# A change to a kernel

A Trainium2 kernel in raw Bass. Each change is traced through the code before it is run; then its result is given, and at the end why.

## The inputs

From the reference program:

~~~python
kernel_name = 'mk_vit_tower_d1_tok_img768_r4_8bcfc3'
~~~

The reference program's inputs, by name, type and shape:

~~~text
x: float32 [64, 3, 224, 224]
L0_tok_W: float32 [768, 192]
L0_tok_b: float32 [192]
L0_tok_pos_table: float32 [197, 192]
L0_tok_class_token: float32 [1, 1, 192]
L0_attn_w_qkv: float32 [576, 192]
L0_attn_b_qkv: float32 [576]
L0_attn_w_proj: float32 [192, 192]
L0_attn_b_proj: float32 [192]
L0_ffn_w1: float32 [192, 96]
L0_ffn_b1: float32 [96]
L0_ffn_w2: float32 [96, 8]
L0_ffn_b2: float32 [8]
L0_ffn_down_w: float32 [8, 192, 256]
L0_ffn_down_b: float32 [8, 256]
L0_ffn_up_w: float32 [8, 256, 192]
L0_ffn_gamma: float32 [192]
L0_ffn_beta: float32 [192]
~~~

## The kernel

This version passes the check below. Parts that the changes do not touch are left out, as marked.

~~~python
from contextlib import ExitStack
import numpy as np
import concourse.bass as bass
from concourse import mybir
F32 = mybir.dt.float32
BF16 = mybir.dt.bfloat16
F16 = mybir.dt.float16
I32 = mybir.dt.int32
U32 = mybir.dt.uint32
ALU = mybir.AluOpType
ACT = mybir.ActivationFunctionType
AXL = mybir.AxisListType
RMAX = bass.bass_isa.ReduceOp.max
B, C_IMG, HW, PATCH = 64, 3, 224, 16
D = 192
SIDE = HW // PATCH
SEQ = SIDE * SIDE + 1
# ... lines 18 to 22 left out
NG = SIDE // 2
ROWS = 2 * B
# ... lines 25 to 28 left out
LN_EPS = 1e-5
# ... lines 30 to 36 left out
NBLK = TOK // BLK
TAIL = TOK % 128
ZW = D + 4
TROWS = 256
REGION = (NBLK + 1) * BLK + TROWS
ZROWS = EXP * REGION + TROWS
YROWS = (NBLK + 1) * BLK
NTILES = 108
NOWHERE = 1 << 24
R = 6
LAG = 2
WSCALE = 64.0
COUPLES = B // 2
# ... lines 50 to 61 left out
def need(eng, sem, value):
    if isinstance(value, int) and value <= 0:
        return
    eng.wait_ge(sem, value)
def need_apart(eng, sem, value, tick):
    need(eng, sem, value)
    if not isinstance(value, int):
        eng.sem_inc(tick, 1)
def repeat(eng, n, body, first=1):
# ... lines 71 to 88 left out
def at(u):
# ... lines 90 to 129 left out
def turn_maxima(nc, p, bank, values, n, sem):
    nc.tensor.transpose(bank[0:n, 0:128], values, p.idf[:]).then_inc(sem, 1)
def spread_maxima(nc, p, bank, n, sem):
    nc.tensor.matmul(bank[:, 128:128 + n], p.ones3[0:n, :], p.diag[0:n, 0:n], start=True, stop=True).then_inc(sem, 1)
# ... lines 134 to 143 left out
class Program:
    def __init__(self, nc, ctx, ins, out):
        self.nc, self.ins, self.out = nc, ins, out
        self.ctx = ctx
        self.early, self.earlier = ExitStack(), []
        f = F32
        sb = self.sb
# ... lines 151 to 155 left out
        self.idf = sb("ident_f32", [128, 128], f)
# ... lines 157 to 162 left out
        self.diag = sb("maxima_diagonal", [3, 3], f)
# ... lines 164 to 166 left out
    def sb(self, name, shape, dt, ctx=None):
        return (ctx or self.ctx).enter_context(self.nc.sbuf_tensor(name, shape, dt))
    def ps(self, name, shape, dt, ctx):
        return ctx.enter_context(self.nc.psum_tensor(name, shape, dt))
    def sems(self, ctx, prefix, names):
        sems = [ctx.enter_context(self.nc.semaphore(f"{prefix}_{n}")) for n in names.split()]
        if ctx is self.early:
            self.earlier += sems
        return sems
    def far(self, ctx, name, shape, dt):
        return ctx.enter_context(self.nc.sbuf_tensor(name, shape, dt, side="right"))
# ... lines 178 to 182 left out
def embed(p):
    nc, I = p.nc, p.ins
    with ExitStack() as c:
# ... lines 186 to 189 left out
        bias = p.sb("tok_bias", [2 * NG, D], F32, c)
        xs = p.sb("x_patches", [ROWS, 2, KCH * 128], F32, c)
        xt = p.sb("x_transposed", [128, 2, KCH * ROWS], F32, c)
        st6 = p.sb("bn6", [ROWS, SIDE, 6], F32, c)
        mv = p.sb("mean_var", [ROWS, SIDE, 2], F32, c)
# ... lines 195 to 197 left out
        (w_in, tab_in, cls_in, id_s, tab_s, cls_s, tab_out, xs_ready, tp_done, xt_ready, mm_done, h_ready, st_done, ag_done,
         g_done, h_out, cls_out) = p.sems(
            p.early, "a", "w_in tab_in cls_in id_s tab_s cls_s tab_out xs_ready tp_done xt_ready mm_done h_ready st_done ag_done "
            "g_done h_out cls_out")
        x_in = p.sems(p.early, "a", "x_in0 x_in1")
        pos_in = p.sems(p.early, "a", "pos_in0 pos_in1")
        x = I["x"].rearrange("b c (g e r) w -> g c b e (r w)", g=NG, r=PATCH)
        h_dst = p.hD[:, 1:, :].rearrange("b (g e wp) d -> g b e (wp d)", g=NG, wp=SIDE)
        with nc.Block() as block:
# ... lines 207 to 231 left out
            def _(act):
                pos = I["L0_tok_pos_table"]
                act.dma_start(table, pos[1:, :].rearrange("(hp wp) d -> hp wp d", hp=SIDE)).then_inc(tab_in, 16)
                act.dma_start(bias[:], I["L0_tok_b"].rearrange("(o d) -> o d", o=1).broadcast_to([2 * NG, D])).then_inc(tab_in, 16)
                act.dma_start(w_tok[:], I["L0_tok_W"].rearrange("(k f) d -> f k d", f=128)).then_inc(w_in, 16)
# ... lines 237 to 250 left out
            def _(pool):
                pool.memset(p.idf[:], 0.0).then_inc(id_s, 1)
# ... lines 253 to 256 left out
                pool.tensor_copy(p.idb[:], p.idf[:]).then_inc(id_s, 1)
# ... lines 258 to 269 left out
            def _(pe):
# ... lines 271 to 285 left out
                pe.wait_ge(w_in, 16)
# ... lines 287 to 292 left out
            def _(dve):
# ... lines 294 to 298 left out
                for g in range(NG):
                    dve.wait_ge(pos_in[g % 2], 16 * (g // 2) + 16)
                    for w in range(SIDE):
# ... lines 302 to 309 left out
                        dve.bn_stats(st6[:, w, :], row).then_inc(st_done, 1)
# ... lines 311 to 313 left out
                    for w in range(SIDE):
                        dve.bn_aggr(mv[:, w, :], st6[:, w, :]).then_inc(ag_done, 1)
                    dve.wait_ge(ag_done, (g + 1) * SIDE)
                    dve.tensor_copy(p.mv[:, SIDE * g:SIDE * (g + 1), :], mv[:]).then_inc(g_done, 1)
def normalise(p):
    nc, I = p.nc, p.ins
    NT = NG * SIDE
    with ExitStack() as c:
# ... lines 322 to 341 left out
        (ld, chain, chain_a, red, w_t, w_ok, b_in, b_mv, y_ready, t_done, x_ready, cls_t,
         q_done, q_max, red2, eps_ok, max_ok, rows_ok, ones_ok, tick_t) = p.sems(
# ... lines 344 to 356 left out
        with nc.Block() as block:
# ... lines 358 to 370 left out
            def _(act):
                act.wait_ge(eps_ok, 1)
                act.activation(t1[:], p.mv[:, :, 1], ACT.Sqrt, bias=p.col(C_EPS, 0, ROWS)).then_inc(chain_a, 1)
                act.activation(cst[:, 10:11], cst[:, 7:8], ACT.Sqrt, bias=p.col(C_EPS)).then_inc(chain_a, 1)
                act.wait_ge(rows_ok, 1)
                for t in range(NG * SIDE // 2):
                    need(act, t_done, t - 1)
                    for u in range(2):
                        at = 2 * t + u
                        ins = act.activation(y[:, t % 2, u, :], p.h[:, at, :], ACT.Identity, scale=rstd[:, at:at + 1],
                                             bias=t0[:, at:at + 1])
# ... lines 382 to 387 left out
            def _(pe):
# ... lines 389 to 393 left out
                pw = pq[:].bitcast(BF16)
# ... lines 395 to 415 left out
                def channels(g, d):
# ... lines 417 to 419 left out
                    first, n = columns(g)
# ... lines 421 to 445 left out
            def _(dve):
# ... lines 447 to 505 left out
                pw = pq[:].bitcast(BF16)
# ... lines 507 to 519 left out
                def spread(g, w2):
# ... lines 521 to 523 left out
                    for dst, src, rows in ((x0, pa[b][:, 0:2, :], 128), (x1, pa[b][0:D1, 2:4, :], D1)):
                        first = 1 + 2 * SIDE * g + 4 * w2
# ... lines 526 to 569 left out
def attend_maxima(p):
    nc = p.nc
    with ExitStack() as c:
# ... lines 573 to 587 left out
        (qk_done, y_ready, used, l_ready, x_ready, s_ready, max_done, nb_ready, exp_done, zero, masks, l_int,
         tick_p) = p.sems(
            p.early, "c", "qk_done y_ready used l_ready x_ready s_ready max_done nb_ready exp_done zero masks l_int "
            "tick_p")
        kk_low = p.sems(p.early, "c", "kk_low0 kk_low1")
        kk_high = p.sems(p.early, "c", "kk_high0 kk_high1")
        saved = p.sems(p.early, "c", "saved0 saved1")
        vsaved = p.sems(p.early, "c", "vsaved0 vsaved1")
        with nc.Block() as block:
            @block.sync
            def _(sp):
                sp.wait_ge(masks, 5)
                def body(n, s, h, turn, last):
# ... lines 601 to 611 left out
                    sp.dma_start(p.vD[bass.ds(n, 1)].rearrange("o p x -> p (o x)"), vs[:, s]).then_inc(vsaved[s], 16)
# ... lines 613 to 617 left out
            def _(pool):
# ... lines 619 to 625 left out
                def integers(n, s, i, g):
# ... lines 627 to 630 left out
                    pool.tensor_scalar(qk[:, s, g], y[:, g % 2], p.col(C_MQ), None, ALU.subtract).then_inc(used, 1)
# ... lines 632 to 652 left out
                def values_second(n, s):
                    need_apart(pool, y_ready, 6 * n + 5, tick_p)
                    for m in range(2):
                        half = slice(64 * m, 64 * m + 64)
# ... lines 657 to 790 left out
            def _(act):
                alpha = act.alloc_register("alpha")
                act.reg_load(alpha, p.sc[0:1, C_ALPHA:C_ALPHA + 1].bitcast(I32))
                def body(n, s, h, turn, last):
                    for w in range(UNITS):
                        need(act, exp_done, units_back(n, w, 2))
                        act.wait_ge(nb_ready, (UNITS + 1) * n + w + 1 + lasts_before(ORDER_MAX, w + 1))
                        for k, to in places(ORDER_MAX[w]):
                            act.activation(gone[:, w % 2, k], ps[(turn + w) % 3][:, k, 0:SEQ], ACT.Exp, scale=alpha,
                                           bias=nb[:, s, to:to + 1],
                                           accum_out=p.lsum[:, bass.ds(n * TILES + to, 1)]).then_inc(exp_done, 1)
# ... lines 802 to 840 left out
def attend(p):
    nc = p.nc
    FIRST = 4
    over = p.earlier
    with ExitStack() as c0:
        turned = p.sb("shift_rows", [PARTS, COUPLES, 128], BF16, c0)
        spans = ((0, FIRST), (FIRST, COUPLES))
# ... lines 848 to 859 left out
        with ExitStack() as c:
# ... lines 861 to 867 left out
            chain, low, red, lnd, split, turn, out_a, out_v = p.sems(p.ctx, "d", "chain low red lnd split turn out_a out_v")
            at_first = p.sems(p.ctx, "d", "at_first_sp at_first_act")
            wide = parts[:, :, 0:72].rearrange("p n (a k x) -> p n a k x", a=4, k=3)
            half = parts[:, :, 72:108].rearrange("p n (a k x) -> p n a k x", a=4, k=3)
            with nc.Block() as block:
# ... lines 873 to 885 left out
                def _(act):
# ... lines 887 to 896 left out
                    for j in (1, 3):
                        act.wait_ge(turn, 8 * j + 8 + 2)
                        act.activation(turned[:, 8 * j:8 * j + 8], pt[j][:], ACT.Copy).then_inc(out_a, 1)
# ... lines 900 to 960 left out
        with ExitStack() as c:
# ... lines 962 to 972 left out
            (init_v, init_p, l_ready, s_ready, e_ready, p_dve, p_pool, o_done, o_out, o_abs, chain, red, placed, apart, tick_v,
             tick_p) = p.sems(
                p.ctx, "e", "init_v init_p l_ready s_ready e_ready p_dve p_pool o_done o_out o_abs chain red placed apart tick_v "
                "tick_p")
            qk_in = p.sems(p.ctx, "e", "qk_in0 qk_in1")
            v_in = p.sems(p.ctx, "e", "v_in0 v_in1")
# ... lines 979 to 992 left out
            with nc.Block() as block:
                @block.sync
                def _(sp):
                    def unfold(n):
                        sp.wait_ge(o_out, 3 * n + 3)
                        sp.dma_start(p.o1[0:D1, bass.ds((2 * n + 1) * SEQ, SEQ)],
                                     p.o1[D1:128, bass.ds(2 * n * SEQ, SEQ)]).then_inc(apart, 16)
                    def load(i, s):
                        n = 2 * i + s
                        need(sp, s_ready, UNITS * (n - 1))
                        sp.dma_start(qd[:, s].rearrange("p g t -> p (g t)"),
                                     p.qD[bass.ds(n, 1)].rearrange("o p x t -> p (o x t)")).then_inc(qk_in[s], 16)
                        sp.dma_start(kd[:, s].rearrange("p g t -> p (g t)"),
                                     p.kD[bass.ds(n, 1)].rearrange("o p x t -> p (o x t)")).then_inc(qk_in[s], 16)
                        need(sp, o_done, 12 * (n - 1))
                        sp.dma_start(vd[:, s], p.vD[bass.ds(n, 1)].rearrange("o p x -> p (o x)")).then_inc(v_in[s], 16)
# ... lines 1009 to 1143 left out
                def _(act):
                    alpha = act.alloc_register("alpha2")
                    act.reg_load(alpha, p.sc[0:1, C_ALPHA:C_ALPHA + 1].bitcast(I32))
                    def body(i, last):
                        for s in range(2):
                            for w in range(UNITS):
# ... lines 1150 to 1154 left out
                                act.activation(ex[:, v % 4, 0:size(u)], src, ACT.Exp, scale=alpha,
                                               bias=p.col(C_LNSA)).then_inc(e_ready, 1)
                    repeat(act, COUPLES // 2, body)
                @block.vector
                def _(dve):
                    dve.reduce_sum(rk[:], p.idf[:].rearrange("p (a q) -> p a q", q=SLOT), axis=AXL.X).then_inc(init_v, 1)
# ... lines 1161 to 1165 left out
                    def outputs(n, t):
                        dve.wait_ge(o_done, 12 * n + (8 if t < 2 else 12))
                        src, o = (pa[:, t], p.o0) if t < 2 else (pb[:], p.o1)
                        first = (2 * n + t % 2) * SEQ
                        less = src[:, SEQ:SEQ + 1]
                        dve.tensor_scalar(o[:, bass.ds(first, 1)], src[:, 0:1], less, None, ALU.subtract)
                        dve.tensor_scalar(o[:, bass.ds(first + 1, SEQ - 1)].rearrange("p (g e wp) -> p g e wp", e=2, wp=SIDE),
                                          src[:, 1:SEQ].rearrange("p (g wp e) -> p g e wp", e=2, wp=SIDE), less, None,
                                          ALU.subtract).then_inc(o_out, 1)
                    def peaks(n):
                        dve.wait_ge(o_out, 3 * n + 3)
# ... lines 1177 to 1217 left out
def is_block(n, values):
    return isinstance(n, int) and n in values
def tiles(nt):
    return [(t, 128 if t < nt - 1 or nt == 4 else TAIL) for t in range(nt)]
def width(nt):
    return BLK if nt == 4 else (nt - 1) * 128 + TAIL
def load_rows(eng, sem, buf, s, src, n, nt):
    if nt == 4:
        eng.dma_start(buf[:, s], src[bass.ds(n * BLK, BLK), :].rearrange("(t p) d -> p t d", p=128)).then_inc(sem, 16)
# ... lines 1227 to 1229 left out
def store_rows(eng, sem, dst, n, buf, s, nt):
    if nt == 4:
        eng.dma_start(dst[bass.ds(n * BLK, BLK), :].rearrange("(t p) d -> p t d", p=128), buf[:, s]).then_inc(sem, 16)
# ... lines 1233 to 1235 left out
def landed(i, nt):
    return 16 * i + 16 if nt == 4 else 16 * i + 32
# ... lines 1238 to 1244 left out
def spread_tiles(a, nt):
    return a.rearrange("p (o d) -> p o d", o=1).broadcast_to([a.shape[0], nt, a.shape[1]])
def project(p, c):
    nc, I = p.nc, p.ins
# ... lines 1249 to 1255 left out
    h2 = p.sb("h2_rows_out", [128, 2, 4, D], F32, c)
    st6 = p.sb("bn6b", [128, 4, 6], F32, c)
    mv = p.sb("mv2", [128, 4, 2], F32, c)
# ... lines 1259 to 1277 left out
    idf = p.sb("row_index_f", [128, 8], F32, c)
# ... lines 1279 to 1285 left out
    (init, bch, yo, oq, pj, h2s, sts, ags, rs, rcp, zs, zbs, zt, ztc, gh, hs, lg, ra, chosen, tick_h, added, pre, rb,
     tick_v, tick_p, wts, nms) = p.sems(
        p.ctx, "f", "init bch yo oq pj h2s sts ags rs rcp zs zbs zt ztc gh hs lg ra chosen here added pre rb "
        "tick_v tick_p wts nms")
    h_in = p.sems(p.ctx, "f", "h_in0 h_in1 h_in2 h_in3")
    h2_out = p.sems(p.ctx, "f", "h2_out0 h2_out1 h2_out2 h2_out3")
    sent = p.sems(p.ctx, "f", "sent0 sent1 sent2 sent3")
# ... lines 1293 to 1314 left out
    def gpsimd(pool):
        pool.memset(p.lg[:], 0.0).then_inc(init, 1)
        pool.memset(p.nmr2[:], 0.0).then_inc(init, 1)
        pool.memset(p.rstd2[:], 0.0).then_inc(init, 1)
        pool.memset(ones[:], 1.0).then_inc(init, 1)
        pool.memset(lower[:], 1.0).then_inc(init, 1)
        pool.iota(place[:], pattern=[[YROWS, 2], [128, 4 * (NBLK + 1)]], base=0, channel_multiplier=1,
                  allow_small_or_imprecise_dtypes=True).then_inc(init, 1)
        pool.wait_ge(init, 6)
        pool.affine_select(out=upper[:], in_=ones[:], compare_op=ALU.is_gt, fill=0.0, base=0,
                           pattern=[[1, 128]], channel_multiplier=-1).then_inc(init, 1)
        pool.affine_select(out=lower[:], in_=lower[:], compare_op=ALU.is_gt, fill=0.0, base=0,
                           pattern=[[1, EXP], [-1, EXP]], channel_multiplier=0).then_inc(init, 1)
        pool.wait_ge(init, 8)
        last_row = pool.alloc_register("last_listed_row")
        pool.reg_mov(last_row, ZROWS - 1)
        def body(n, s, i, nt):
            pool.wait_ge(zbs, n + 1)
            need_apart(pool, rb, RB * (n + 1), tick_p)
            for a, z in enumerate((za, zb)):
                for t, rows in tiles(nt):
# ... lines 1336 to 1339 left out
    def scalar(act):
        act.wait_ge(p.gate_in, 96)
        act.wait_ge(init, 8)
        def hidden(n, nt):
            act.wait_ge(gh, n + 1)
            need(act, lg, n)
            act.activation(hid[:, 0:width(nt)], pg[0:GATE, 0:width(nt)], ACT.Gelu, bias=b1[:]).then_inc(hs, 1)
        def body(n, s, i, nt):
            m = width(nt)
            cols = bass.ds(4 * n, 4) if nt == 4 else slice(4 * n, 4 * n + 4)
            act.wait_ge(ags, n + 1)
            need(act, nms, n - 1)
            act.activation(dev[:, s % 2, 0:nt], mv[:, 0:nt, 1], ACT.Sqrt, bias=p.col(C_EPS)).then_inc(rs, 1)
            if not is_block(n, [0]):
                hidden(n - 1, 4)
            act.wait_ge(h2s, n + 1)
            store_rows(act, h2_out[s], dst, n, h2, s % 2, nt)
            act.wait_ge(nms, n + 1)
            need(act, zt, n - 3)
            need(act, sent[s], 128 * i)
            for t, rows in tiles(nt):
                at = bass.ds(4 * n + t, 1)
                ins = act.activation(za[0:rows, s, t, 0:D], h2[0:rows, s % 2, t], ACT.Identity, scale=p.rstd2[0:rows, at],
                                     bias=p.nmr2[0:rows, at])
            ins.then_inc(zs, 1)
            for a, z in enumerate((za, zb)):
# ... lines 1366 to 1376 left out
    def tensor(pe):
        pe.wait_ge(p.gate_in, 96)
        pe.wait_ge(bch, 10)
        pe.wait_ge(init, 8)
        def output(n, s, nt):
            s = s % 2
            pe.wait_ge(oq, 2 * n + 2)
            need(pe, h2s, n)
            for t, rows in tiles(nt):
                nc.tensor.matmul(pview(t)[0:rows], oq0[:, s, t * 128:t * 128 + rows], p.wp0[:], start=True, stop=False)
                last = nc.tensor.matmul(pview(t)[0:rows], oq1[:, s, t * 128:t * 128 + rows], p.wp1[:], start=False, stop=True)
            last.then_inc(pj, 1)
# ... lines 1389 to 1394 left out
        def logits(n, s, nt):
            pe.wait_ge(hs, n + 1)
            need(pe, ra, RA * (n - 1))
            for t, rows in tiles(nt):
# ... lines 1399 to 1411 left out
        output(0, 0, 4)
        def body(n, s, i, nt):
            first = isinstance(n, int) and n == 0
            if not first:
                gate(n - 1, 4)
            if nt == 4:
                output(n + 1, (s + 1) % Z, 4)
            if not first:
                logits(n - 1, s - 1, 4)
            if not is_block(n, [0, 1]):
# ... lines 1422 to 1424 left out
            for t, rows in tiles(nt):
                nc.tensor.transpose(pt[:, 0, t * 128:t * 128 + rows], za[0:rows, s, t, 0:128], p.idf[0:rows, 0:rows])
                last = nc.tensor.transpose(pt[0:D1, 1, t * 128:t * 128 + rows], za[0:rows, s, t, 128:D], p.idf[0:rows, 0:rows])
# ... lines 1428 to 1433 left out
    def vector(dve):
        def quantise(n, s, m):
            need(dve, oq, 2 * n)
            dve.tensor_scalar(yo0[:, 0:m], p.o0[:, bass.ds(n * BLK, m)], p.col(C_CO), MAGIC, ALU.mult, ALU.add).then_inc(yo, 1)
            dve.tensor_scalar(yo1[:, 0:m], p.o1[0:D1, bass.ds(n * BLK, m)], p.col(C_CO, 0, D1), MAGIC, ALU.mult, ALU.add).then_inc(yo, 1)
            dve.wait_ge(yo, 2 * n + 2)
            need(dve, pj, n - 1)
            dve.tensor_scalar(oq0[:, s % 2, 0:m], yo0[:, 0:m], MAGIC, None, ALU.subtract).then_inc(oq, 1)
            dve.tensor_scalar(oq1[0:D1, s % 2, 0:m], yo1[:, 0:m], MAGIC, None, ALU.subtract).then_inc(oq, 1)
        def choose(n, s, nt):
            link = chain_from(dve, ra, RA * n)
            dve.wait_ge(lg, n + 1)
            ls = p.lg[:, bass.ds(4 * n, 4), :] if nt == 4 else p.lg[:, 4 * n:4 * n + 4, :]
            if nt == 4:
                link(dve.tensor_tensor(ls, pl[s % 2][:], spread_tiles(b2[:], 4), ALU.add))
            else:
                dve.tensor_tensor(ls[:, 0:2], pl[s % 2][:, 0:2], spread_tiles(b2[:], 2), ALU.add)
# ... lines 1451 to 1457 left out
            dve.tensor_tensor(flat(eq), flat(eq), spread_tiles(lower[:].rearrange("p e k -> p (e k)"), 4), ALU.mult).then_inc(ra, 1)
# ... lines 1459 to 1477 left out
            dve.tensor_tensor(lm, sel[:].rearrange("p a t e -> p a (t e)"), spread_tiles(lv, 2), ALU.mult).then_inc(ra, 1)
# ... lines 1479 to 1481 left out
            cols = bass.ds(8 * n, 8) if nt == 4 else slice(8 * n, 8 * n + 8)
# ... lines 1483 to 1488 left out
        def index(n, s, i, nt):
            dve.wait_ge(pre, n + 1)
            link = chain_from(dve, rb, RB * n)
            link(dve.tensor_tensor(pos[:], pc[:], spread_tiles(p.base[:], 4), ALU.add))
            link(dve.tensor_tensor(selm[:].rearrange("p a t e -> p a (t e)"), sel[:].rearrange("p a t e -> p a (t e)"),
                                   spread_tiles(pos[:].rearrange("p t e -> p (t e)"), 2), ALU.mult))
            link(dve.tensor_reduce(idf[:], selm[:].rearrange("p a t e -> p (a t) e"), op=ALU.add, axis=AXL.X))
            need(dve, sent[s], 128 * i)
            dve.tensor_copy(idx[:, s], idf[:]).then_inc(rb, 1)
# ... lines 1498 to 1501 left out
        rows = slice(D1, KB)
        link(dve.tensor_scalar(brow[rows], brow[rows], p.col(C_ISOUT, D1, KB), None, ALU.mult))
        for j in range(3):
            link(dve.tensor_copy(bpart[rows, j], brow[rows]))
            if j < 2:
                link(dve.tensor_tensor(brow[rows], brow[rows], bpart[rows, j], ALU.subtract))
        link(dve.tensor_scalar(bpart[rows, 3], bpart[rows, 0], p.idf[rows, D1:D1 + 1], None, ALU.mult))
        link(dve.scalar_tensor_tensor(out=bpart[rows, 3], in0=bpart[rows, 1], scalar=p.idf[rows, D1 + 1:D1 + 2],
                                      in1=bpart[rows, 3], op0=ALU.mult, op1=ALU.add))
        link(dve.scalar_tensor_tensor(out=p.wp1[rows], in0=bpart[rows, 2], scalar=p.idf[rows, D1 + 2:D1 + 3],
# ... lines 1512 to 1515 left out
        link(dve.memset(mv[:], 1.0))
        dve.wait_ge(init, 8)
        def body(n, s, i, nt):
            b = s % 2
            dve.wait_ge(pj, n + 1)
            dve.wait_ge(h_in[s], landed(i, nt))
            need(dve, h2_out[(s - 2) % Z], 16 * i if s < 2 else 16 * i + 16)
            need(dve, zs, n - 1)
            for t, rows in tiles(nt):
                ins = dve.scalar_tensor_tensor(out=h2[0:rows, b, t], in0=pview(t)[0:rows], scalar=p.col(C_SOUT, 0, rows),
# ... lines 1526 to 1528 left out
            for t, rows in tiles(nt):
                ins = dve.bn_stats(st6[0:rows, t], h2[0:rows, b, t])
            ins.then_inc(sts, 1)
            need(dve, nms, n)
            need(dve, rs, n)
            need_apart(dve, sts, n + 1, tick_v)
            for t, rows in tiles(nt):
                ins = dve.bn_aggr(mv[0:rows, t], st6[0:rows, t])
            ins.then_inc(ags, 1)
# ... lines 1538 to 1540 left out
            at = bass.ds(4 * n, nt)
            dve.reciprocal(p.rstd2[:, at], dev[:, b, 0:nt]).then_inc(rcp, 1)
            dve.wait_ge(rcp, n + 1)
            dve.wait_ge(ags, n + 1)
            dve.scalar_tensor_tensor(out=p.nmr2[:, at], in0=mv[:, 0:nt, 0], scalar=-1.0, in1=p.rstd2[:, at],
                                     op0=ALU.mult, op1=ALU.mult).then_inc(nms, 1)
            if not is_block(n, [0, 1]):
# ... lines 1548 to 1558 left out
def plan(p, c, far):
# ... lines 1560 to 1564 left out
    nt = p.far(far, "list_tiles", [128, 8], F32)
# ... lines 1566 to 1572 left out
    add = p.far(far, "tile_add", [1, NTILES], F32)
# ... lines 1574 to 1580 left out
    init, chain, tot, starts, go, ex, gchain = p.sems(p.ctx, "g", "init chain tot starts go ex gchain")
# ... lines 1582 to 1586 left out
    def start(pool):
        pool.iota(p.tile[:], pattern=[[1, NTILES]], base=0, channel_multiplier=0, allow_small_or_imprecise_dtypes=True).then_inc(init, 1)
        pool.memset(p.pad[:], 0.0).then_inc(init, 1)
        pool.wait_ge(init, 2)
        pool.memset(p.pad[:, :, D:D + 1], float(NOWHERE)).then_inc(init, 1)
    def sync(sp):
        sp.wait_ge(init, 3)
        def pad(first):
            sp.dma_start(p.zs[first, :].rearrange("(q t) d -> q t d", t=2), p.pad[:]).then_inc(p.padded, 16)
        pad(slice(EXP * REGION, EXP * REGION + TROWS))
        sp.wait_ge(starts, 1)
        for k in range(EXP):
            first = sp.value_load(pidu[0:1, k:k + 1], min_val=0, max_val=ZROWS - TROWS)
            pad(bass.ds(first, TROWS))
# ... lines 1601 to 1603 left out
    def scalar(act):
        act.wait_ge(p.wts, 80)
        act.wait_ge(p.oq, 2 * (NBLK + 1))
        act.activation(p.d1a[:], flat(p.dw1[:]), ACT.Copy, scale=WSCALE).then_inc(p.hi, 1)
        for w, h, _ in weights:
            act.activation(h[:], flat(w[:]), ACT.Copy, scale=WSCALE).then_inc(p.hi, 1)
    def vector(dve):
        link = make_link(dve, chain)
        dve.wait_ge(init, 3)
# ... lines 1613 to 1619 left out
        link(dve.tensor_scalar(nt[:], nt[:], MAGIC, None, ALU.subtract))
# ... lines 1621 to 1625 left out
        link(dve.tensor_tensor(step[:], offs[:, 1:8], offs[:, 0:7], ALU.subtract))
# ... lines 1627 to 1638 left out
        for k in range(1, LAG + R):
            at = lead[:, k:k + NTILES - R + 1:R]
            link(dve.scalar_tensor_tensor(out=code[:], in0=at, scalar=float(EXP ** k), in1=code[:], op0=ALU.mult, op1=ALU.add))
# ... lines 1642 to 1646 left out
        dve.scalar_tensor_tensor(out=p.d1b[0:D1, :], in0=flat(p.dw1[0:D1]), scalar=WSCALE, in1=p.d1a[0:D1, :],
                                 op0=ALU.mult, op1=ALU.subtract).then_inc(p.lo, 1)
        dve.memset(p.d1b[D1:128, :], 0.0).then_inc(p.lo, 1)
        for k, (w, h, l) in enumerate(weights):
            dve.wait_ge(p.hi, k + 2)
            dve.scalar_tensor_tensor(out=l[:], in0=flat(w[:]), scalar=WSCALE, in1=h[:], op0=ALU.mult,
                                     op1=ALU.subtract).then_inc(p.lo, 1)
# ... lines 1654 to 1658 left out
    def gates_vector(dve):
        link = make_link(dve, gchain)
        link(dve.tensor_tensor(p.lg[:].rearrange("p (n t) e -> p n t e", t=4), p.lg[:].rearrange("p (n t) e -> p n t e", t=4),
                               lab[:, :, 0, :].rearrange("p n (t o) -> p n t o", o=1).broadcast_to([128, NBLK + 1, 4, EXP]), ALU.subtract))
        dve.sem_inc(go, 1)
        link(dve.tensor_tensor(pb[:], lab[:, :, 1, :], lab[:, :, 0, :], ALU.subtract))
# ... lines 1665 to 1674 left out
        link(dve.tensor_tensor(p.wa[:], r1[:], s1f, ALU.mult))
        link(dve.tensor_tensor(p.wb[:], pbf, s1f, ALU.mult))
        dve.sem_inc(p.weighed, 1)
    return start, sync, tensor, scalar, vector, gates_scalar, gates_vector
def experts_of(eng, p, i, k0=0):
    v = eng.value_load(p.texp[0:1, bass.ds(i, 1)], min_val=0, max_val=EXP ** (LAG + R) - 1)
    return {k: (v // EXP ** (k + LAG)) % EXP for k in range(k0, R)}
def experts(p, c, far):
# ... lines 1683 to 1697 left out
    (zt, zhs, zls, dn, gs, ghs, gls, up, ys, pl, tick_p, tick_s) = p.sems(
        p.ctx, "h", "zt zhs zls dn gs ghs gls up ys pl tick_p tick_s")
    z_in = p.sems(p.ctx, "h", " ".join(f"z_in{k}" for k in range(R)))
    sent = p.sems(p.ctx, "h", " ".join(f"sent{k}" for k in range(R)))
# ... lines 1702 to 1708 left out
    def sync(sp):
# ... lines 1710 to 1715 left out
        def body(i, last):
            for k in range(R):
                j = R * i + k
                start = sp.value_load(p.trow[0:1, bass.ds(j, 1)], min_val=0, max_val=ZROWS - TROWS)
                need_apart(sp, zt, j + 1 - R, tick_s)
                need_apart(sp, pl, j + 1 - R, tick_s)
                sp.dma_start(zin[:, k, :, 0:ZW], p.zs[bass.ds(start, TROWS), :].rearrange("(p t) d -> p t d", t=T)).then_inc(z_in[k], 16)
        repeat(sp, NB, body)
    def gpsimd(pool):
        def places(i, k):
            need_apart(pool, z_in[k], 16 * i + 16, tick_p)
            need_apart(pool, sent[k], 16 * T * i, tick_p)
            pool.tensor_copy(to[:, k], zin[:, k, :, D:D + 1].rearrange("p t o -> p (t o)")).then_inc(pl, 1)
        def send(i, k):
            j = R * i + k
            need_apart(pool, ys, j + 1, tick_p)
            need_apart(pool, pl, j + 1, tick_p)
# ... lines 1733 to 1748 left out
    def tensor(pe):
        def rows_in(i, k):
# ... lines 1751 to 1753 left out
            for t in range(T):
                cols = slice(t * 128, (t + 1) * 128)
                nc.tensor.transpose(pt[k % ZB][:, 0, cols], zin[:, k, t, 0:128], p.idf[:])
                last = nc.tensor.transpose(pt[k % ZB][:, 1, cols], zin[:, k, t, 128:256], p.idf[:])
            last.then_inc(zt, 1)
        def down(i, k, e):
# ... lines 1760 to 1763 left out
            for m in range(2):
                o = pd[b][:, m]
                cols = bass.ds(e * HID + m * 128, 128)
# ... lines 1767 to 1772 left out
        def back_up(i, k, e):
# ... lines 1774 to 1776 left out
            need(pe, ys, j - 1)
            for t in range(T):
                rows = slice(t * 128, (t + 1) * 128)
                first = True
                for m in range(2):
                    cols = bass.ds(e * 2 * D + m * D, D)
                    for w, v in ((p.uh, gh), (p.uh, gl), (p.ul, gh)):
                        last = nc.tensor.matmul(pu[b][:, t, 0:D], v[:, k % G, m, rows], w[:, cols], start=first,
                                                stop=(m == 1 and w is p.ul))
                        first = False
# ... lines 1787 to 1805 left out
    def scalar(act):
# ... lines 1807 to 1811 left out
        def gelu(i, k, e):
# ... lines 1813 to 1815 left out
            for m in range(2):
                act.activation(g[:, k % 2, m], pd[k % 2][:, m], ACT.Gelu,
                               scale=1.0 / WSCALE, bias=p.db[:, bass.ds(e * 2 + m, 1)]).then_inc(gs, 1)
        def out(i, k):
# ... lines 1820 to 1822 left out
            act.copy(y[:, k], pu[k % 2][:, :, 0:D]).then_inc(ys, 1)
# ... lines 1824 to 1833 left out
                elif not (isinstance(i, int) and i == 0):
                    out(i - 1, k - LAG + R)
            if last:
                for k in range(R - LAG, R):
                    out(i, k)
        repeat(act, NB, body, 2)
    def vector(dve):
        def rest_of_z(i, k):
            j = R * i + k
            dve.wait_ge(zhs, j + 1)
            need(dve, dn, j + 1 - ZB)
            b = k % ZB
            dve.tensor_tensor(zl[:, b], pt[b][:, 0], zh[:, b, 0], ALU.subtract).then_inc(zls, 1)
            dve.tensor_tensor(zh[D1:128, b, 1], pt[b][0:D1, 1], zh[0:D1, b, 1], ALU.subtract).then_inc(zls, 1)
        def split_g(i, k):
            j = R * i + k
            b = k % 2
            dve.wait_ge(gs, 2 * j + 2)
            need(dve, up, j + 1 - G)
            dve.tensor_copy(gh[:, k % G], g[:, b]).then_inc(ghs, 1)
            dve.wait_ge(ghs, j + 1)
            dve.tensor_tensor(gl[:, k % G], g[:, b], gh[:, k % G], ALU.subtract).then_inc(gls, 1)
        for k in range(NEXT):
            rest_of_z(0, k)
        def body(i, last):
            for k in range(R):
                in_advance(rest_of_z, i, k, last)
                split_g(i, k)
        repeat(dve, NB, body)
    return sync, gpsimd, tensor, scalar, vector
def finish(p, c):
    nc, I = p.nc, p.ins
    S = 4
    gam = p.sb("gamma", [128, D], F32, c)
    bet = p.sb("beta", [128, D], F32, c)
    ya = p.sb("sum_a", [128, S, 4, D], F32, c)
# ... lines 1870 to 1889 stand in the diff
    o_out = p.sems(p.ctx, "i", "o_out0 o_out1 o_out2 o_out3")
    src, dst = rows_of(p.h2D), rows_of(p.out)
    def spans(nt):
        return [(slice(0, 4), 128)] if nt == 4 else [(slice(0, 2), 128), (slice(2, 3), TAIL)]
    def sync(sp):
        sp.dma_start(gam[:], I["L0_ffn_gamma"].rearrange("(o d) -> o d", o=1).broadcast_to([128, D])).then_inc(w_in, 16)
        sp.dma_start(bet[:], I["L0_ffn_beta"].rearrange("(o d) -> o d", o=1).broadcast_to([128, D])).then_inc(w_in, 16)
        sp.wait_ge(p.h2_out[0], 16 * (NBLK // 4) + 32)
        for s in range(1, 4):
            sp.wait_ge(p.h2_out[s], 16 * (NBLK // 4))
        for n in range(S):
            load_rows(sp, h_in[n], h2, n, src, n, 4)
        for sem in p.summed:
            sp.wait_ge(sem, 16 * (TROWS // 128) * (NTILES // R))
        def body(n, s, i, nt):
            need(sp, wsum, n - 3)
# ... lines 1906 to 1941 stand in the diff
            for t, rows in tiles(nt):
                o = pw[s % 2][0:rows, t, 0:D]
                nc.tensor.matmul(o, dga[0:rows, s % 2, t, 0:rows], ya[0:rows, s, t], start=True, stop=False)
                last = nc.tensor.matmul(o, dgb[0:rows, s % 2, t, 0:rows], yb[0:rows, s, t], start=False, stop=True)
# ... lines 1946 to 1967 stand in the diff
            act.wait_ge(h_in[s], landed(i, nt))
            need(act, rsum, n - 3)
            for t, rows in tiles(nt):
                at = bass.ds(4 * n + t, 1)
# ... lines 1972 to 1984 stand in the diff
        for s in range(1, S):
            act.wait_ge(o_out[s], 16 * (NBLK // S))
    def vector(dve):
# ... lines 1988 to 2033 stand in the diff
        p = Program(nc, ctx, ins, out)
        with ExitStack() as c:
            p.h = p.sb("h_rows_all", [ROWS, NG * SIDE, D], F32, c)
            p.hmax = p.sb("h_max", [ROWS, NG * SIDE], F32, c)
            p.hmin = p.sb("h_min", [ROWS, NG * SIDE], F32, c)
            p.mv = p.sb("h_mean_var", [ROWS, NG * SIDE, 2], F32, c)
            p.cls = p.sb("class_row", [128, D], F32, c)
            embed(p)
            mid = ExitStack()
            far = lambda name, shape, dt: mid.enter_context(nc.sbuf_tensor(name, shape, dt, side="right"))
            p.smax = far("score_max", [128, COUPLES, TILES], F32)
            p.lsum = far("exp_sum", [128, COUPLES * TILES], F32)
            after = ExitStack()
            far = lambda name, shape, dt: after.enter_context(nc.sbuf_tensor(name, shape, dt, side="right"))
            p.x0 = far("xq_t0", [128, B, SEQ], BF16)
            p.x1 = far("xq_t1", [KB, B, SEQ], BF16)
            p.x0f = p.x0[:].rearrange("p b t -> p (b t)")
            p.x1f = p.x1[:].rearrange("p b t -> p (b t)")
            p.wslot0 = far("w_slots0", [128, GRP, 4, SLOT], BF16)
            p.wslot1 = far("w_slots1", [KB, GRP, 4, SLOT], BF16)
            p.wv0 = far("w_v0", [128, D], BF16)
            p.cw1 = far("w_qkv1", [KB, 3 * D], BF16)
            normalise(p)
        with after:
            attend_maxima(p)
        p.o0 = p.far(mid, "channels_t0", [128, (NBLK + 1) * BLK], F32)
        p.o1 = p.far(mid, "channels_t1", [128, (NBLK + 1) * BLK], F32)
        p.brow = p.sb("b_proj_rows", [KB, D], F32)
        p.w1a = p.sb("gate_w1a", [128, GATE], F32)
        p.w1b = p.sb("gate_w1b", [D1, GATE], F32)
        p.w2 = p.sb("gate_w2", [GATE, EXP], F32)
        p.b1 = p.sb("gate_b1", [GATE, 1], F32)
        p.b2 = p.sb("gate_b2", [128, EXP], F32)
        p.gate_in, = p.sems(p.ctx, "l", "gate_in")
        attend(p)
# ... lines 2069 to 2073 left out
        p.wa = p.sb("weight_first", [128, NT4], F32)
        p.wb = p.sb("weight_second", [128, NT4], F32)
# ... lines 2076 to 2080 left out
def last_stages(p, mid):
    nc = p.nc
    p.counted, p.cleared, p.tabled, p.padded, p.hi, p.lo, p.weighed = p.sems(
                p.ctx, "l", "counted cleared tabled padded hi lo weighed")
# ... lines 2085 to 2142 left out
    arrays, ins = {}, {}
# ... lines 2144 to 2146 left out
        ins[name] = nc.dram_tensor(f"in_{name}", a.shape, mybir.dt.from_np(a.dtype), kind="ExternalInput").ap()
# ... lines 2148 to 2151 left out
~~~

## The check

Each version is built for the chip and then run in the instruction-level simulator with its race detector on. The run must end, and the outputs must be finite and agree with the reference within bounds. A version can fail by a data race, a semaphore race, a deadlock, NaN or inf, wrong values, a read of memory that it has not written, or a refusal by the build. The simulator fills memory that was never written with NaN and refuses most reads of bytes that still belong to an earlier tile. The race detector takes semaphore waits and drains, with what follows from them, as order. Queue order serves between TensorE's matmuls and transposes, except in the row-tile case below; on another engine it does not order a compute instruction's write after an earlier compute instruction's read, whatever the distance. It also counts as data races, when nothing orders them, two engines on one PSUM bank and 32-partition quadrant, reads included; two matmuls from different row tiles of one tiling mode into one bank and quadrant; and two Pool instructions in which different Q7 cores both read or both write the same 16 partitions, the cores being counted from each operand's start partition. A wait on an engine's compute instruction covers its earlier compute instructions. Most reads of SBUF or PSUM bytes last written under another tensor's name are refused, padding included.

## Change 1, to the kernel above

~~~diff
--- before.py
+++ after.py
@@ -1870,20 +1870,18 @@
     yb = p.sb("sum_b", [128, S, 4, D], F32, c)
     h2 = p.sb("h2_in", [128, S, 4, D], F32, c)
     z = p.sb("z_in", [128, S, 4, D], F32, c)
-    r = p.sb("res", [128, S, 4, D], F32, c)
+    r = p.sb("res", [128, 2, 4, D], F32, c)
     dga = p.sb("first_diagonals", [128, 2, 4, 128], F32, c)
     dgb = p.sb("second_diagonals", [128, 2, 4, 128], F32, c)
-    nmean = p.sb("neg_mean3", [128, 2, 4], F32, c)
     pw = [p.ps(f"weighted{k}", [128, 4, 256], F32, c) for k in range(2)]
     y = p.sb("y_rows", [128, S, 4, D], F32, c)
     st6 = p.sb("bn6c", [128, 4, 6], F32, c)
-    mv = p.sb("mv3", [128, 4, 2], F32, c)
-    ve = p.sb("ve3", [128, 4], F32, c)
-    rs3 = p.sb("rstd3", [128, S, 4], F32, c)
-    nm3 = p.sb("neg_mean_rstd3", [128, S, 4], F32, c)
+    mv = p.sb("mv3", [128, 2, 4, 2], F32, c)
+    ve = p.sb("ve3", [128, 2, 4], F32, c)
     half = p.sb("half3", [128, 4], F32, c)
-    (init, w_in, zr, first, second, wsum, rsum, sts, ags, ves, rsd, nms, ns, gb, ys, zd, tick_v, tick_t) = p.sems(
-        p.ctx, "i", "init w_in zr first second wsum rsum sts ags ves rsd nms ns gb ys zd tick_v tick_t")
+    rs3 = p.sb("rstd3", [128, 2, 4], F32, c)
+    (init, w_in, diag, wsum, rsum, sts, ags, ves, rsd, scaled, based, ys, zd, tick_v, tick_t, tick_p) = p.sems(
+        p.ctx, "i", "init w_in diag wsum rsum sts ags ves rsd scaled based ys zd tick_v tick_t tick_p")
     h_in = p.sems(p.ctx, "i", "h_in0 h_in1 h_in2 h_in3")
     a_in = p.sems(p.ctx, "i", "a_in0 a_in1 a_in2 a_in3")
     b_in = p.sems(p.ctx, "i", "b_in0 b_in1 b_in2 b_in3")
@@ -1906,36 +1904,27 @@
             load_rows(sp, a_in[s], ya, s, p.yD[0:YROWS, :], n, nt)
             load_rows(sp, b_in[s], yb, s, p.yD[YROWS:2 * YROWS, :], n, nt)
             if not is_block(n, range(S)):
-                need(sp, ys, n - 3)
+                need(sp, zd, n - 3)
+                need(sp, based, n - 3)
                 load_rows(sp, h_in[s], h2, s, src, n, nt)
         blocks(sp, body, S)
     def gpsimd(pool):
         pool.memset(half[:], -0.5).then_inc(init, 1)
         pool.wait_ge(init, 1)
         pool.wait_ge(w_in, 32)
-        def affine(n, s, nt):
-            pool.wait_ge(ns, n + 1)
-            for k, (tt, rows) in enumerate(spans(nt)):
-                w = tt.stop - tt.start
-                rv = r[0:rows, s, tt]
-                pool.tensor_tensor(rv, rv, spread_tiles(gam[0:rows], w), ALU.mult).then_inc(zr, 1)
-                pool.wait_ge(zr, n + k + 1)
-                ins = pool.tensor_tensor(rv, rv, spread_tiles(bet[0:rows], w), ALU.add)
-            ins.then_inc(gb, 1)
         def body(n, s, i, nt):
-            pool.wait_ge(ves, n + 1)
-            need(pool, ns, n - 3)
-            pool.tensor_tensor(rs3[:, s, 0:nt], ve[:, 0:nt], half[:, 0:nt], ALU.pow).then_inc(rsd, 1)
-            pool.wait_ge(rsd, n + 1)
-            pool.tensor_tensor(nm3[:, s, 0:nt], nmean[:, s % 2, 0:nt], rs3[:, s, 0:nt], ALU.mult).then_inc(nms, 1)
-            if not is_block(n, [0]):
-                affine(n - 1, (s - 1) % S, 4)
+            need_apart(pool, h_in[s], landed(i, nt), tick_p)
+            need_apart(pool, o_out[s], 16 * i, tick_p)
+            for tt, rows in spans(nt):
+                ins = pool.tensor_tensor(y[0:rows, s, tt], h2[0:rows, s, tt], spread_tiles(bet[0:rows], tt.stop - tt.start), ALU.add)
+            ins.then_inc(based, 1)
+            need_apart(pool, ves, n + 1, tick_p)
+            need_apart(pool, ys, n - 1, tick_p)
+            pool.tensor_tensor(rs3[:, s % 2, 0:nt], ve[:, s % 2, 0:nt], half[:, 0:nt], ALU.pow).then_inc(rsd, 1)
         blocks(pool, body, S)
-        affine(NBLK, 0, 3)
     def tensor(pe):
         def body(n, s, i, nt):
-            pe.wait_ge(first, n + 1)
-            pe.wait_ge(second, n + 1)
+            pe.wait_ge(diag, n + 1)
             need(pe, rsum, n - 1)
             need_apart(pe, a_in[s], landed(i, nt), tick_t)
             need_apart(pe, b_in[s], landed(i, nt), tick_t)
@@ -1946,22 +1935,18 @@
             last.then_inc(wsum, 1)
         blocks(pe, body, S)
     def scalar(act):
-        def normal(n, s, nt):
-            act.wait_ge(nms, n + 1)
-            for t, rows in tiles(nt):
-                ins = act.activation(r[0:rows, s, t], r[0:rows, s, t], ACT.Identity, scale=rs3[0:rows, s, t:t + 1],
-                                     bias=nm3[0:rows, s, t:t + 1])
-            ins.then_inc(ns, 1)
         def diagonals(n, s, nt):
             need(act, wsum, n - 1)
             for t, rows in tiles(nt):
-                ins = act.activation(dgb[:, s % 2, t], p.idf[:], ACT.Copy, scale=p.wb[:, bass.ds(4 * n + t, 1)])
-            ins.then_inc(second, 1)
-        act.wait_ge(p.weighed, 1)
-        diagonals(0, 0, 4)
+                at = bass.ds(4 * n + t, 1)
+                act.activation(dga[:, s % 2, t], p.idf[:], ACT.Copy, scale=p.wa[:, at])
+                ins = act.activation(dgb[:, s % 2, t], p.idf[:], ACT.Copy, scale=p.wb[:, at])
+            ins.then_inc(diag, 1)
         def store(n, s, nt):
             act.wait_ge(ys, n + 1)
             store_rows(act, o_out[s], dst, n, y, s, nt)
+        act.wait_ge(p.weighed, 1)
+        diagonals(0, 0, 4)
         def body(n, s, i, nt):
             if not is_block(n, [NBLK]):
                 diagonals(n + 1, s + 1, 4)
@@ -1972,13 +1957,9 @@
                 ins = act.activation(z[0:rows, s, t], h2[0:rows, s, t], ACT.Identity, scale=p.rstd2[0:rows, at],
                                      bias=p.nmr2[0:rows, at])
             ins.then_inc(zd, 1)
-            if not is_block(n, [0]):
-                normal(n - 1, (s - 1) % S, 4)
-                if not is_block(n, [1, 2]):
-                    store(n - 3, (s - 3) % S, 4)
+            if not is_block(n, [0, 1]):
+                store(n - 2, (s - 2) % S, 4)
         blocks(act, body, S)
-        normal(NBLK, 0, 3)
-        store(NBLK - 2, 2, 4)
         store(NBLK - 1, 3, 4)
         store(NBLK, 0, 3)
         act.wait_ge(o_out[0], 16 * (NBLK // S) + 32)
@@ -1988,46 +1969,42 @@
         dve.wait_ge(w_in, 32)
         dve.memset(mv[:], 1.0).then_inc(ags, 1)
         dve.wait_ge(ags, 1)
-        def residual(n, s, i, nt):
-            dve.wait_ge(gb, n + 1)
-            need(dve, o_out[s], 16 * i)
-            for tt, rows in spans(nt):
-                ins = dve.tensor_tensor(y[0:rows, s, tt], r[0:rows, s, tt], h2[0:rows, s, tt], ALU.add)
+        def output(n, s, nt):
+            b = s % 2
+            dve.wait_ge(rsd, n + 1)
+            dve.wait_ge(scaled, n + 1)
+            dve.wait_ge(based, n + 1)
+            for t, rows in tiles(nt):
+                ins = dve.scalar_tensor_tensor(out=y[0:rows, s, t], in0=r[0:rows, b, t], scalar=rs3[0:rows, b, t:t + 1],
+                                               in1=y[0:rows, s, t], op0=ALU.mult, op1=ALU.add)
             ins.then_inc(ys, 1)
-        def diagonals(n, s, nt):
-            need(dve, wsum, n - 1)
-            for t, rows in tiles(nt):
-                ins = dve.tensor_scalar(dga[:, s % 2, t], p.idf[:], p.wa[:, bass.ds(4 * n + t, 1)], None, ALU.mult)
-            ins.then_inc(first, 1)
-        diagonals(0, 0, 4)
         def body(n, s, i, nt):
-            if not is_block(n, [NBLK]):
-                diagonals(n + 1, s + 1, 4)
+            b = s % 2
             dve.wait_ge(wsum, n + 1)
             dve.wait_ge(zd, n + 1)
-            if not is_block(n, [0, 1, 2, 3]):
-                need(dve, ys, n - 3)
+            need(dve, ys, n - 1)
             for tt, rows in spans(nt):
-                ins = dve.tensor_tensor(r[0:rows, s, tt], pw[s % 2][0:rows, tt, 0:D], z[0:rows, s, tt], ALU.add)
+                ins = dve.tensor_tensor(r[0:rows, b, tt], pw[b][0:rows, tt, 0:D], z[0:rows, s, tt], ALU.add)
             ins.then_inc(rsum, 1)
             dve.wait_ge(rsum, n + 1)
             for t, rows in tiles(nt):
-                ins = dve.bn_stats(st6[0:rows, t], r[0:rows, s, t])
+                ins = dve.bn_stats(st6[0:rows, t], r[0:rows, b, t])
             ins.then_inc(sts, 1)
+            need(dve, rsd, n - 1)
             need_apart(dve, sts, n + 1, tick_v)
             for t, rows in tiles(nt):
-                ins = dve.bn_aggr(mv[0:rows, t], st6[0:rows, t])
+                ins = dve.bn_aggr(mv[0:rows, b, t], st6[0:rows, t])
             ins.then_inc(ags, 1)
             dve.wait_ge(ags, n + 2)
-            need(dve, rsd, n)
-            need(dve, nms, n - 1)
-            dve.tensor_scalar(nmean[:, s % 2, 0:nt], mv[:, 0:nt, 0], -1.0, None, ALU.mult)
-            dve.tensor_scalar(ve[:, 0:nt], mv[:, 0:nt, 1], LN_EPS, None, ALU.add).then_inc(ves, 1)
-            if not is_block(n, [0, 1]):
-                residual(n - 2, (s - 2) % S, i - 1 if s < 2 else i, 4)
+            dve.tensor_scalar(ve[:, b, 0:nt], mv[:, b, 0:nt, 1], LN_EPS, None, ALU.add).then_inc(ves, 1)
+            for t, rows in tiles(nt):
+                ins = dve.scalar_tensor_tensor(out=r[0:rows, b, t], in0=r[0:rows, b, t], scalar=mv[0:rows, b, t, 0:1],
+                                               in1=gam[0:rows], op0=ALU.subtract, op1=ALU.mult)
+            ins.then_inc(scaled, 1)
+            if not is_block(n, [0]):
+                output(n - 1, (s - 1) % S, 4)
         blocks(dve, body, S)
-        residual(NBLK - 1, 3, NBLK // S - 1, 4)
-        residual(NBLK, 0, NBLK // S, 3)
+        output(NBLK, 0, 3)
     return sync, gpsimd, tensor, scalar, vector
 def build(nc, ins, out):
     with ExitStack() as ctx:
~~~

### Trace

1. The hunks, in order.
 - Allocations: `r` goes from 4 slots to 2. `mv`, `ve` and `rs3` have two slots. `nmean` and `nm3` go. The semaphores become `diag`, `scaled`, `based`, `tick_p` and the rest, 15 names in place of 18.
 - `sync`: the reload of `h2` waits on `zd` and `based` instead of `ys`.
 - `gpsimd`: writes `y = h2 + bet`, then `rs3`. The affine part and `nm3` go.
 - `tensor`: one wait on `diag` replaces `first` and `second`.
 - `scalar`: writes both `dga` and `dgb`. `normal` goes. The store lags by 2 instead of 3.
 - `vector`: `(r - mean) * gam` in place, then `output` does `r * rs3 + y` into `y`. The DVE diagonals go.

2. Constants. SEQ = 14*14+1 = 197, and 64*197 = 12608 rows. BLK is 4 tiles of 128 = 512, so NBLK = 24 with 320 rows over: two tiles of 128 and one of 64. Blocks 0 to 24, the tail in slot 0 with i = 6, which agrees with `output(NBLK, 0, 3)` and `o_out[0], 16 * (NBLK // S) + 32`. `blocks` itself is left out. Its bodies index `h_in[s]`, so s is a Python integer and `b = s % 2` is one too. SBUF use shrinks: `r` alone loses 2*4*192*4 = 6144 bytes per partition.

3. The arithmetic. The old result was ((r*rstd - mean*rstd)*gam + bet) + h2. The new one is (r - mean)*gam, times rstd, plus (h2 + bet). In `scalar_tensor_tensor` op0 joins in0 and the scalar, op1 joins in1: subtract then mult, and mult then add. The values agree up to rounding. `rs3` is still ve to the power -0.5 with `half` at -0.5.

4. Diagonals on ACT. Is `p.wa` ready, when ACT waits only for `p.weighed`? The DVE issues `link(... p.wa ...)`, `link(... p.wb ...)`, then `dve.sem_inc(p.weighed, 1)`. The body of `make_link` is left out. The old code read `p.wb` behind the same count, and `p.wa` is issued earlier on the same engine, so a count that covers `wb` covers `wa`. The `[128,1]` fp32 scale is a legal pointer operand. The last call, `diagonals(24, 4, 4)` from body 23, reads column 99 of `wa`; the removed DVE code read the same one. Slot 4 % 2 = 0 is right.
 Reuse: `need(act, wsum, n - 1)` inside diagonals(n) means the matmuls of block n-2 have finished, the last users of that slot. `diag` rides on the last `dgb` activation and covers the earlier `dga` ones. The PE wait `diag >= n+1` is enough.

5. PSUM. `pw[k]` is 128 x 4 x 256 fp32, 4 KiB, two banks each. PE writes `pw[n%2]` after `rsum >= n-1`, so the DVE's read of block n-2 is done. The DVE reads after `wsum >= n+1`. While it reads block n, PE may only write the other pair. In `finish` no other engine touches these banks.

6. `r` with two slots. Block n = 2 writes `r[:,0]`, last read by output(0). `need(dve, ys, n - 1)` asks ys >= 1, raised by the last instruction of output(0). At n = 10 it asks 9, which is output(8); at n = 24, 23, which is output(22). Only the DVE touches `r`.
 Within a block: the add raises `rsum`, waited before `bn_stats`. `bn_stats` raises `sts`, waited through `need_apart(dve, sts, n + 1, tick_v)`, so the in-place write comes after that read. `output` waits `scaled >= n+1` before reading. The Trainium skill warns that VectorE's DRAIN does not make a same-engine read-after-write safe; each such pair here has its own wait.

7. `mv` and `st6`. `mv` is memset whole, with `ags` going to 1, and waited. `bn_aggr` of block n makes `ags` n+2, waited before `ve` and before the mean is used as a pointer scalar, which is the stale-read case that the skill page describes. Can `bn_aggr` of block 2 overwrite `mv[:,0]` while the scaling of block 0 reads its mean? output(0), at the end of body 1, waits `scaled >= 1`; the `ve` instruction of block 0 is earlier on the same queue and is covered. The same holds for every n.
 `st6` has one slot: `bn_stats` of block n follows `ags >= n+1` from body n-1.
 In the tail, rows 64 to 127 of tile 2 in `mv` hold block 22's figures, which are finite. `ve` therefore reads only written bytes under the same name.

8. `ve` and `rs3`. `ve[:,b]` is rewritten at n after `need(dve, rsd, n - 1)`: pow of block n-2 has read it. Pool reads after `ves >= n+1`. `rs3[:, s%2]` is rewritten after `ys >= n-1`, meaning output(n-2) has read it. output(n) waits `rsd >= n+1`. All counts match one increment per block.

9. `y` now has two writers. Pool writes `y[s]` after `o_out[s] >= 16*i`. For n = 4, i = 1: store(0) has landed. For n = 24, i = 6: blocks 0, 4, 8, 12, 16 and 20 give 96 = 16*6. That store was issued after `ys`, so the DVE's write precedes it. The DVE's in-place write follows `based >= n+1`, and the ACT store follows `ys >= n+1`. Do the rows match? `spans(3)` gives tiles 0 and 1 on 128 rows and tile 2 on 64, as `tiles(3)` does. Every element that the DVE reads in `y` was written by Pool in that block.

10. `h2`. Readers are now ACT (`z`) and Pool (`based`). Loading block n needs `zd >= n-3` and `based >= n-3`, block n-4 in both. Pool waits `landed(i, nt)`: 16 at i = 0, 96 at block 20, 128 for the tail with its two DMAs. Could the tail's increments meet Pool's wait for block 20? Those loads are issued after `based >= 21`, which comes after that wait. `o_out` is alike: the next store on the slot depends on `based` of this block.

11. `z[s]` is rewritten after `rsum >= n-3`, block n-4. It has the same four slots.

12. Progress. DVE body n needs `wsum` n+1 and `zd` n+1. ACT body n needs `wsum >= n` for the diagonals of n+1, `rsum >= n-3`, and `ys >= n-1` for store(n-2). That is output(n-2) in DVE body n-1, which needs `zd >= n`, raised in ACT body n-1. PE block n needs `diag >= n+1`, raised in ACT body n-1. Pool body n needs `o_out` of block n-4, issued in ACT body n-2, then `ves` from DVE body n before output(n-1), and `ys >= n-1` from body n-1. output(n-1) needs `rsd >= n`, Pool body n-1. Every dependency points backwards. At the end, output(24) needs `rsd` 25 from Pool body 24, which wants `ys >= 23`, given in body 23. ACT body 24 stores block 22, then 23 and 24 follow. No cycle.

13. Legality. Pool touches only SBUF fp32 operands, all starting at partition 0, with `bet` broadcast by `spread_tiles` as a `tensor_tensor` input. The new DVE instructions have two SBUF tensor inputs and an SBUF pointer scalar, all starting in quadrant 0, so the skill's hang condition for inputs in different quadrants is not met. `tick_p` is declared, and no removed name is still used in the printed lines of `finish`.

14. Earlier stages. Pool now writes `y` as soon as `h2` lands. Whether any finish buffer shares bytes with an earlier stage lies in left-out lines; the printed lines show no such overlap.

15. No fault was met. The riskiest new access is the DVE's in-place update of the `y` that Pool writes, closed by `dve.wait_ge(based, n + 1)` before it and `need_apart(pool, o_out[s], 16 * i, tick_p)` on reuse. The forecast is that the version passes.

Verdict before the run: it passes the check (chance of passing: 88 in 100).

### Result

The version passed the check.

## Why change 1 passed

A near version failed with a data race:

~~~text
RaceCondition: Single-core race (core 0)
WRITE(res) without proper synchronization with prior op READ(res) which is DVE instruction #3180, but this WRITE is only synchronized with DVE instructions through #3174.
Prior Instruction I-19640 : DVE TensorScalarPtr wait:S[i_based]>=1 out=[dt.float32@y_rows_set:[[3072, 128], [1, 192]]] in=[dt.float32@res_set:[[1536, 128], [1, 192]], dt.float32@rstd3_set:[[8, 128], [1, 1]], dt.float32@y_rows_set:[[3072, 128], [1, 192]]] op0=AluOpType.mult reverse0=False op1=AluOpType.add reverse1=False apply_transpose=False is_tensor_scalar_addr=False is_scalar_tensor_tensor=True is_tensor_tensor_scan=False negate_second_output=False 
[cut]
~~~

From that version to this one:

~~~diff
--- before.py
+++ after.py
@@ -1983,4 +1983,5 @@
             dve.wait_ge(wsum, n + 1)
             dve.wait_ge(zd, n + 1)
+            need(dve, ys, n - 1)
             for tt, rows in spans(nt):
                 ins = dve.tensor_tensor(r[0:rows, b, tt], pw[b][0:rows, tt, 0:D], z[0:rows, s, tt], ALU.add)
~~~

`r` shrinks from four slots to two, so the sum of block 2, `dve.tensor_tensor(r[0:rows, b, tt], pw[b]..., z..., ALU.add)`, writes the slot that `output(0)` read at the end of body 1. Both are DVE instructions. The rule, from the stated check, is that queue order on an engine other than TensorE does not order a compute instruction's write after an earlier compute instruction's read.

`need(dve, ys, n - 1)` supplies the order. At n = 2 it asks for ys >= 1, raised by the last instruction of `output(0)`; at n = 24 it asks for 23, raised by `output(22)`.

The near version lacks only that line. Its message names I-19640 as the prior read: it waits on `based` >= 1, writes `y_rows` and reads `res`, `rstd3` and `y_rows`, which is `output(0)`. The message does not name the write, which is likely block 2's sum. The remaining waits do not reach that read: `wsum` and `zd` of block 2 can both be raised before ACT waits for `ys` in `store(0)`. The detector accordingly found the write ordered only through #3174, while the read is #3180.

In the kernel before the change, `r` had four slots and `need(dve, ys, n - 3)` guarded the reuse.

On a chip. No chip run of this version is shown, and a pass in the simulator leaves that open.

The trace in hindsight. The forecast was right. Step 6 decided it: it names the two-slot reuse of `r` and the `ys` wait with the right counts, and the near run shows that this line is needed. Step 1 is false in "15 names in place of 18": the new list has 16 names. The result settles the checker's side of the doubts in steps 4 and 14 for this build. Step 2 (`blocks`), step 4 (`make_link`) and step 14 (the placement of buffers) touched left-out lines. Step 15 ranks the in-place update of `y` as the riskiest access; the run with a missing wait points to `r` instead.

To carry over. When a change cuts the slots of a buffer, recompute for each reuse which semaphore count covers the last read of that slot, also when reader and writer are both on VectorE, because the check does not take queue order there as order.
